# Pre-norm causal attention, then a top-2 mixture of experts with residuals

A Trainium2 kernel in Tile, and a series of changes to it. Each change is traced through the code, then its result is given.

The kernel keeps the residual stream `xr` in SBUF and runs sixteen-head causal attention over 32 steps, one per head pair j and 512-token group g. Each step makes split-precision q and k, finds row maxima in `max_unit` calls, and then walks key blocks with `scores` and `times_v` and finishes in `end_parts`. A planned list `work`, sorted by slot number, feeds a first-in queue, so the written order of projections, maxima and outputs is fixed by `plan` times and by `ensure`. After `at.close()` releases the attention pools, the second half normalises, routes each token to two of eight experts and streams nine experts (the shared one first) through double-buffered weight tiles. Pool slots and tracked dependencies order the engines.

## The reference

~~~python
import numpy as np
import jax
import jax.numpy as jnp
def _softmax(x, axis=-1):
    return jax.nn.softmax(x, axis=axis)
def _gelu(x):
    return jax.nn.gelu(x, approximate=True)
def _silu(x):
    return jax.nn.silu(x)
def _sigmoid(x):
    return jax.nn.sigmoid(x)
def _layernorm(x, axis=-1, eps=1e-05):
    m = jnp.mean(x, axis=axis, keepdims=True)
    v = jnp.var(x, axis=axis, keepdims=True)
    return (x - m) / jnp.sqrt(v + eps)
def _scatter_add(tgt, idx, src, axis=0):
    return tgt.at[idx].add(src)
def _segment_sum(src, seg, n):
    return jax.ops.segment_sum(src, seg, n)
kernel_name = 'mk_seq_preln_d1_jaxref_r8_f338ad'
def setup_inputs(seed: int=0):
    np.random.seed(seed)
    _w = jnp.asarray
    def _L0_attn_setup():
        import jax, jax.numpy as jnp
        import numpy as np
        B, S, E, H, D = (4, 256, 128, 16, 64)
        def _large_negative_number(dtype):
            return jnp.asarray(-0.7 * jnp.finfo(dtype).max, dtype=dtype)
        key = jax.random.key(seed)
        k1, k2, k3 = jax.random.split(key, 3)
        x = jax.random.normal(k1, (B, S, E), dtype=jnp.float32)
        qkv_w = jax.random.normal(k2, (E, H, 3 * D), dtype=jnp.float32) * (1.0 / np.sqrt(E))
        qkv_b = jnp.zeros((H, 3 * D), dtype=jnp.float32)
        out_w = jax.random.normal(k3, (H, D, E), dtype=jnp.float32) * (1.0 / np.sqrt(H * D))
        out_b = jnp.zeros((E,), dtype=jnp.float32)
        return {'x': x, 'qkv_w': qkv_w, 'qkv_b': qkv_b, 'out_w': out_w, 'out_b': out_b}
    _L0_attn_in = _L0_attn_setup()
    def _L0_ffn_setup():
        import jax, jax.numpy as jnp
        import numpy as np
        TOP_K = 2
        def _ffn(x, gw, uw, dw):
            return jax.nn.silu(x @ gw.T) * (x @ uw.T) @ dw.T
        key = jax.random.key(seed)
        ks = jax.random.split(key, 8)
        w = lambda k, shape: jax.random.normal(k, shape, jnp.float32) * 0.02
        return dict(x=jax.random.normal(ks[0], (4, 256, 128), jnp.float32), gate_w=w(ks[1], (8, 128)), expert_gate=w(ks[2], (8, 352, 128)), expert_up=w(ks[3], (8, 352, 128)), expert_down=w(ks[4], (8, 128, 352)), shared_gate=w(ks[5], (352, 128)), shared_up=w(ks[6], (352, 128)), shared_down=w(ks[7], (128, 352)))
    _L0_ffn_in = _L0_ffn_setup()
    _d = {'L0_attn_x': _L0_attn_in['x'], 'L0_attn_qkv_w': _L0_attn_in['qkv_w'], 'L0_attn_qkv_b': _L0_attn_in['qkv_b'], 'L0_attn_out_w': _L0_attn_in['out_w'], 'L0_attn_out_b': _L0_attn_in['out_b'], 'L0_ffn_gate_w': _L0_ffn_in['gate_w'], 'L0_ffn_expert_gate': _L0_ffn_in['expert_gate'], 'L0_ffn_expert_up': _L0_ffn_in['expert_up'], 'L0_ffn_expert_down': _L0_ffn_in['expert_down'], 'L0_ffn_shared_gate': _L0_ffn_in['shared_gate'], 'L0_ffn_shared_up': _L0_ffn_in['shared_up'], 'L0_ffn_shared_down': _L0_ffn_in['shared_down']}
    _x0 = _d['L0_attn_x']
    _d['L0_attn_x'] = jax.random.normal(jax.random.fold_in(jax.random.key(seed), 1), (1, 2048, 128), dtype=_x0.dtype)
    del _x0
    return _d
def reference(L0_attn_x, L0_attn_qkv_w, L0_attn_qkv_b, L0_attn_out_w, L0_attn_out_b, L0_ffn_gate_w, L0_ffn_expert_gate, L0_ffn_expert_up, L0_ffn_expert_down, L0_ffn_shared_gate, L0_ffn_shared_up, L0_ffn_shared_down):
    def _L0_attn_ref(x, qkv_w, qkv_b, out_w, out_b):
        import jax, jax.numpy as jnp
        import numpy as np
        B, S, E, H, D = (4, 256, 128, 16, 64)
        def _large_negative_number(dtype):
            return jnp.asarray(-0.7 * jnp.finfo(dtype).max, dtype=dtype)
        qkv = jnp.einsum('bse,ehd->bshd', x, qkv_w) + qkv_b
        q, k, v = jnp.split(qkv, 3, axis=-1)
        logits = jnp.einsum('bqhd,bkhd->bhqk', q, k)
        logits = logits / jnp.sqrt(jnp.asarray(q.shape[-1], logits.dtype))
        mask = jnp.tril(jnp.ones((q.shape[1], q.shape[1]), dtype=jnp.bool_))
        logits = jnp.where(mask, logits, _large_negative_number(logits.dtype))
        probs = jax.nn.softmax(logits, axis=-1)
        attn = jnp.einsum('bhqk,bkhd->bqhd', probs, v)
        return jnp.einsum('bqhd,hde->bqe', attn, out_w) + out_b
    def _L0_ffn_ref(x, gate_w, expert_gate, expert_up, expert_down, shared_gate, shared_up, shared_down):
        import jax, jax.numpy as jnp
        import numpy as np
        TOP_K = 2
        def _ffn(x, gw, uw, dw):
            return jax.nn.silu(x @ gw.T) * (x @ uw.T) @ dw.T
        B, S, H = x.shape
        xf = x.reshape(-1, H)
        T = xf.shape[0]
        E = expert_gate.shape[0]
        shared = _ffn(xf, shared_gate, shared_up, shared_down)
        logits = xf @ gate_w.T
        probs = jax.nn.softmax(logits, axis=-1)
        topw, topi = jax.lax.top_k(probs, TOP_K)
        topw = topw / (topw.sum(-1, keepdims=True) + 1e-20)
        comb = jnp.zeros((T, E), xf.dtype).at[jnp.arange(T)[:, None], topi].add(topw)
        def body(acc, ws):
            gw, uw, dw, wcol = ws
            return (acc + _ffn(xf, gw, uw, dw) * wcol[:, None], None)
        routed, _ = jax.lax.scan(body, jnp.zeros_like(xf), (expert_gate, expert_up, expert_down, comb.T))
        return (shared + routed).reshape(B, S, H)
    x = L0_attn_x
    x = x + _L0_attn_ref(_layernorm(x, axis=-1), L0_attn_qkv_w, L0_attn_qkv_b, L0_attn_out_w, L0_attn_out_b)
    x = x + _L0_ffn_ref(_layernorm(x, axis=-1), L0_ffn_gate_w, L0_ffn_expert_gate, L0_ffn_expert_up, L0_ffn_expert_down, L0_ffn_shared_gate, L0_ffn_shared_up, L0_ffn_shared_down)
    return x
_drawn_inputs = setup_inputs
def setup_inputs(seed=0):
    import zlib
    import numpy as np
    out = dict(_drawn_inputs(seed))
    spreads = {'L0_attn_qkv_b': (0.0, 0.1), 'L0_attn_out_b': (0.0, 0.1)}
    factors = {'L0_ffn_gate_w': 8.0,
     'L0_ffn_expert_gate': 8.0,
     'L0_ffn_expert_up': 8.0,
     'L0_ffn_expert_down': 8.0,
     'L0_ffn_shared_gate': 5.962,
     'L0_ffn_shared_up': 5.923,
     'L0_ffn_shared_down': 5.963}
    for name, (base, spread) in spreads.items():
        noise = np.random.default_rng([zlib.crc32(name.encode()), seed]).standard_normal(out[name].shape)
        drawn = base * np.exp(spread * noise) if base else spread * noise
        out[name] = jnp.asarray(drawn.astype(out[name].dtype))
    for name, factor in factors.items():
        out[name] = (out[name] * factor).astype(out[name].dtype)
    return out
~~~

## The kernel

This version passes the check below.

~~~python
from contextlib import ExitStack
import concourse.bass as bass
import concourse.tile as tile
from concourse import mybir
from concourse._compat import with_exitstack
from concourse.bass import ts
from concourse.masks import make_identity
F32 = mybir.dt.float32
F32R = mybir.dt.float32r
BF16 = mybir.dt.bfloat16
AF = mybir.ActivationFunctionType
ALU = mybir.AluOpType
AX = mybir.AxisListType
P = 128
W = 512
F32_MAX = 3.4028234663852886e38
MASKED = -0.7 * F32_MAX
LN_EPS = 1e-5
@with_exitstack
def attention_then_moe(
    ctx: ExitStack,
    tc: tile.TileContext,
    x: bass.AP,
    qkv_w: bass.AP,
    qk_b: bass.AP,
    v_b: bass.AP,
    out_w: bass.AP,
    out_b: bass.AP,
    gate_w: bass.AP,
    w_gate: bass.AP,
    w_up: bass.AP,
    w_down: bass.AP,
    out: bass.AP,
):
    nc = tc.nc
    _, S, E = x.shape
    _, _, H, D = qkv_w.shape
    F, NX, _ = w_down.shape
    NE = NX - 1
    NT = S // P
    NP = H // 2
    NG = S // W
    NB = W // P
    SCALE = 1.0 / D**0.5
    FCH = [(f0, min(P, F - f0)) for f0 in range(0, F, P)]
    NFC = len(FCH)
    x2 = x.rearrange("b (t p) e -> p (b t) e", p=P)
    out2 = out.rearrange("b (t p) e -> p (b t) e", p=P)
    const = ctx.enter_context(tc.tile_pool(name="const", bufs=1))
    small = ctx.enter_context(tc.tile_pool(name="small", bufs=3))
    xr = const.tile([P, NT, E], F32, name="xr")
    for g in range(NG):
        nc.sync.dma_start(xr[:, ts(g, NB), :], x2[:, ts(g, NB), :])
    bqk = const.tile([P, 2, NP], F32, name="bqk")
    wo = const.tile([P, NP, E], F32, name="wo")
    gwT = const.tile([E, NE], F32, name="gwT")
    bvT = const.tile([P, NP], F32, name="bvT")
    ob = const.tile([P, E], F32, name="ob")
    nc.scalar.preload_act_table_set("natural_log_exp_and_others")
    ident = const.tile([P, P], F32, name="ident")
    make_identity(nc, ident)
    ones = const.tile([P, D], F32, name="ones")
    nc.vector.memset(ones, 1.0)
    mask = const.tile([P, W], F32, name="mask")
    nc.gpsimd.memset(mask, 0.0)
    nc.gpsimd.affine_select(
        out=mask[:, W - P :],
        in_=mask[:, W - P :],
        compare_op=ALU.is_ge,
        fill=MASKED,
        base=0,
        pattern=[[-1, P]],
        channel_multiplier=1,
    )
    enum = const.tile([P, NB, NE], F32, name="enum")
    for e in range(NE):
        nc.gpsimd.memset(enum[:, :, e : e + 1], float(e - NE))
    comb = const.tile([P, NT, NE], F32, name="comb")
    psum = ctx.enter_context(tc.tile_pool(name="psum", bufs=2, space=bass.MemoryType.PSUM))
    def bank(name):
        return psum.tile([P, W], F32, tag="m", name=name)
    def layernorm(g, tag, norm):
        stats = small.tile([P, NB, 6], F32, tag="stats", name=f"stats_{tag}{g}")
        mv = small.tile([P, NB, 2], F32, tag="mv", name=f"mv_{tag}{g}")
        for t in range(NB):
            nc.vector.bn_stats(stats[:, t, :], xr[:, NB * g + t, :])
        for t in range(NB):
            nc.vector.bn_aggr(mv[:, t, :], stats[:, t, :])
        ve = small.tile([P, NB], F32, tag="ve", name=f"ve_{tag}{g}")
        nc.vector.tensor_scalar_add(ve, mv[:, :, 1], LN_EPS)
        rstd = small.tile([P, NB], F32, tag="rstd", name=f"rstd_{tag}{g}")
        nc.scalar.activation(rstd, ve, AF.Ln)
        nc.scalar.activation(rstd, rstd, AF.Exp, scale=-0.5)
        fix = small.tile([P, NB], F32, tag="fix", name=f"fix_{tag}{g}")
        nc.vector.tensor_mul(fix, rstd, rstd)
        nc.vector.tensor_mul(fix, fix, ve)
        nc.vector.tensor_scalar(fix, fix, -0.5, 1.5, ALU.mult, ALU.add)
        nc.vector.tensor_mul(rstd, rstd, fix)
        xn = norm.tile([P, NB, E], F32, tag="aT", name=f"xn_{tag}{g}", bufs=3)
        for t in range(NB):
            nc.vector.tensor_scalar(
                xn[:, t, :],
                xr[:, NB * g + t, :],
                mv[:, t, 0:1],
                rstd[:, t : t + 1],
                ALU.subtract,
                ALU.mult,
            )
        return xn
    def transposed(g, xn, tag):
        pt = bank(f"pt_{tag}{g}")
        for t in range(NB):
            nc.tensor.transpose(pt[:, ts(t, P)], xn[:, t, :], ident)
        return pt
    def route(g, zT):
        def t8(tag):
            return small.tile([P, NB, NE], F32, tag=tag, name=f"{tag}_{g}")
        def t1(tag):
            return small.tile([P, NB], F32, tag=tag, name=f"{tag}_{g}")
        def wide(t):
            return t.unsqueeze(2).to_broadcast([P, NB, NE])
        pr = bank(f"pr_{g}")
        for t in range(NB):
            nc.tensor.matmul(
                pr[:, ts(t, NE)], zT[:, ts(NB * g + t, P)], gwT, start=True, stop=True
            )
        lg = t8("lg")
        nc.vector.tensor_copy(lg.rearrange("p t e -> p (t e)"), pr[:, : NB * NE])
        def first_best(logits, k):
            best = t1(f"best{k}")
            nc.vector.tensor_reduce(best, logits, AX.X, ALU.max)
            eq = t8(f"eq{k}")
            nc.vector.tensor_tensor(eq, logits, wide(best), ALU.is_equal)
            nc.vector.tensor_mul(eq, eq, enum)
            low = t1(f"low{k}")
            nc.vector.tensor_reduce(low, eq, AX.X, ALU.min)
            hot = t8(f"hot{k}")
            nc.vector.tensor_tensor(hot, enum, wide(low), ALU.is_equal)
            return best, hot
        best, hot1 = first_best(lg, 1)
        rest = t8("rest")
        nc.vector.scalar_tensor_tensor(rest, hot1, -0.9 * F32_MAX, lg, ALU.mult, ALU.add)
        _, hot2 = first_best(rest, 2)
        nc.vector.tensor_add(hot1, hot1, hot2)
        pe = t8("pe")
        nc.vector.tensor_sub(pe, lg, wide(best))
        nc.scalar.activation(pe, pe, AF.Exp)
        tot = t1("tot")
        nc.vector.tensor_reduce(tot, pe, AX.X, ALU.add)
        nc.vector.reciprocal(tot, tot)
        nc.vector.tensor_mul(pe, pe, wide(tot))
        nc.vector.tensor_mul(pe, pe, hot1)
        top = t1("top")
        nc.vector.tensor_reduce(top, pe, AX.X, ALU.add)
        nc.vector.tensor_scalar_add(top, top, 1e-20)
        nc.vector.reciprocal(top, top)
        nc.vector.tensor_mul(comb[:, ts(g, NB), :], pe, wide(top))
    at = ExitStack()
    pool = at.enter_context(tc.tile_pool(name="attn", bufs=2))
    psp = at.enter_context(tc.tile_pool(name="psp", bufs=2, space=bass.MemoryType.PSUM))
    once = at.enter_context(tc.tile_pool(name="once", bufs=1))
    QD = 4
    raws, whls = {}, {}
    def load_w(q):
        raws[q] = pool.tile([E, 3, QD, D], F32, tag="wq", name=f"wq_{q}")
        nc.scalar.dma_start(raws[q], qkv_w[:, :, ts(q, QD), :])
    def split_w(q, engs):
        raw = raws.pop(q)
        t = pool.tile([E, 2, 3, QD, D], F32R, tag="whl", name=f"whl_{q}")
        engs[0](t[:, 0], raw)
        engs[1](t[:, 1], raw, t[:, 0].bitcast(F32))
        whls[q] = t
    load_w(0)
    nc.scalar.dma_start(bqk, qk_b)
    load_w(1)
    nc.sync.dma_start(wo, out_w.rearrange("(j two) d e -> (two d) j e", two=2))
    nc.sync.dma_start(bvT, v_b)
    nc.sync.dma_start(ob, out_b.partition_broadcast(P))
    nc.sync.dma_start(gwT, gate_w)
    xh = once.tile([E, S], F32R, name="xh")
    xl = once.tile([E, S], F32R, name="xl")
    Q = 32
    negs = []
    for r in range(2):
        neg = once.tile([P, NB, Q + 1], F32, name=f"neg{r}")
        nc.vector.memset(neg, 0.0)
        negs.append(neg)
    NK = 2 * NG - 1
    kts = []
    for r in range(NK):
        kt = once.tile([P, 4, W], F32R, name=f"kt{r}")
        for sl in (1, 3):
            nc.scalar.activation(
                kt[D : D + 1, sl, :], mask[D : D + 1, :], AF.Exp, scale=0.0
            )
        kts.append(kt)
    steps = [(j, g) for j in range(NP) for g in range(NG)]
    qts, vts = {}, {}
    made, maxed = set(), set()
    def kt_of(j, g):
        return kts[(j * NG + g) % NK]
    act = nc.scalar.activation
    up, dn = slice(0, D), slice(D, 2 * D)
    def qk_parts(s, which):
        j, g = steps[s]
        held = {}
        def low(dst, rows, hi):
            nc.vector.scalar_tensor_tensor(
                dst,
                held["pq"][rows],
                bqk[rows, which, j : j + 1],
                hi.bitcast(F32),
                ALU.add,
                ALU.subtract,
            )
        def high(dst, rows):
            act(dst, held["pq"][rows], AF.Identity, bias=bqk[rows, which, j : j + 1])
        def first():
            w = whls[2 * j // QD]
            hs = slice(2 * j % QD, 2 * j % QD + 2)
            cols = ts(g, W)
            pq = held["pq"] = bank(f"pq_{s}_{which}")
            nc.tensor.matmul(pq, w[:, 0, which, hs, :], xh[:, cols], start=True, stop=False)
            nc.tensor.matmul(pq, w[:, 0, which, hs, :], xl[:, cols], start=False, stop=False)
            nc.tensor.matmul(pq, w[:, 1, which, hs, :], xh[:, cols], start=False, stop=True)
            if which == 0:
                qts[s] = pool.tile([P, 4, W], F32R, tag="qt", name=f"qt_{s}", bufs=4)
            t = held["t"] = qts[s] if which == 0 else kt_of(j, g)
            high(t[up, 0, :], up)
            low(t[dn, 0, :] if which == 0 else t[up, 1, :], up, t[up, 0, :])
        def second():
            t = held["t"]
            high(t[dn, 2, :], dn)
            low(t[up, 2, :] if which == 0 else t[up, 3, :], dn, t[dn, 2, :])
        def third():
            t = held["t"]
            if which == 0:
                high(t[up, 1, :], up)
                high(t[up, 3, :], dn)
            else:
                high(t[dn, 0, :], up)
                high(t[up, 2, :], dn)
            made.add((s, which))
        return [(first, 571, 663), (second, 571, 663), (third, 1142, 0)]
    def v_parts(q, g):
        def half(i):
            if i == 0:
                vts[q, g] = pool.tile([P, NB, QD * D], F32, tag="vt", name=f"vt_{q}_{g}", bufs=6)
            vt, w = vts[q, g], whls[q]
            pv = bank(f"pv_{q}_{g}_{i}").rearrange("p (t c) -> p t c", t=2)
            for t in range(2):
                tok = ts(NB * g + 2 * i + t, P)
                nc.tensor.matmul(pv[:, t, :], xh[:, tok], w[:, 0, 2], start=True, stop=False)
                nc.tensor.matmul(pv[:, t, :], xh[:, tok], w[:, 1, 2], start=False, stop=False)
                nc.tensor.matmul(pv[:, t, :], xl[:, tok], w[:, 0, 2], start=False, stop=True)
            nc.scalar.copy(vt[:, 2 * i : 2 * i + 2, :], pv)
            made.add((q, g, i))
        return [(lambda i=i: half(i), 478, 0) for i in range(2)]
    mxs = {}
    def max_unit(s, b, c):
        j, g = steps[s]
        if (b, c) == (0, 0):
            mxs[s] = small.tile([P, 2, NB, NG], F32, tag="mx", name=f"mx_{s}")
        mx = mxs[s]
        last = c == g
        cw = (b + 1) * P if last else W
        for h in range(2):
            rows = slice(h * D, (h + 1) * D)
            sc = psp.tile([P, W], F32, tag="sm", name=f"sm_{s}_{b}_{c}_{h}")
            nc.tensor.matmul(
                sc[:, :cw],
                qts[s][rows, 2 * h, ts(b, P)],
                kt_of(j, c)[rows, 2 * h, :cw],
                start=True,
                stop=True,
            )
            m = mx[:, h, b, c : c + 1]
            if last:
                junk = pool.tile([P, W], BF16, tag="junk", name=f"junk_{s}_{b}_{h}")
                nc.vector.tensor_tensor_reduce(
                    out=junk[:, :cw],
                    in0=sc[:, :cw],
                    in1=mask[:, W - cw :],
                    scale=1.0,
                    scalar=-F32_MAX,
                    op0=ALU.add,
                    op1=ALU.max,
                    accum_out=m,
                )
            else:
                nc.vector.tensor_reduce(m, sc, AX.X, ALU.max)
    def max_parts(s):
        j, g = steps[s]
        def done():
            neg = negs[s % 2]
            nc.vector.tensor_reduce(
                neg[:, :, 0 : Q + 1 : Q],
                mxs.pop(s)[:, :, :, : g + 1].rearrange("p h b c -> p b h c"),
                AX.X,
                ALU.max,
                negate=True,
            )
        def turn():
            neg = negs[s % 2]
            pm = bank(f"pm_{s}")
            for b in range(NB):
                nc.tensor.transpose(pm[: Q + 1, ts(b, P)], neg[:, b, :], ident)
            for h in range(2):
                nc.scalar.copy(qts[s][D : D + 1, 2 * h + 1, :], pm[Q * h : Q * h + 1, :])
            maxed.add(s)
        return [(done, 0, 100), (turn, 956, 0)]
    accs, probs, avs = {}, {}, {}
    def order_of(g):
        return [NB * g + t for t in range(NB)] + list(range(NB * g))
    def scores(s, i):
        j, g = steps[s]
        kb = order_of(g)[i]
        q0 = max(0, kb - NB * g) * P
        kt, kc = kt_of(j, kb // NB), ts(kb % NB, P)
        qt = qts[s]
        p = pool.tile(
            [P, 2, W], F32, tag="acc" if i == 0 else "p", name=f"p_{s}_{i}", bufs=2 if i == 0 else 4
        )
        for h in range(2):
            st = psp.tile([P, W], F32, tag="st", name=f"st_{s}_{i}_{h}")
            nc.tensor.matmul(
                st[:, q0:], kt[:, 2 * h, kc], qt[:, 2 * h, q0:], start=True, stop=False
            )
            nc.tensor.matmul(
                st[:, q0:],
                kt[: D + 1, 2 * h + 1, kc],
                qt[: D + 1, 2 * h + 1, q0:],
                start=False,
                stop=True,
            )
            nc.scalar.activation(p[:, h, q0:], st[:, q0:], AF.Exp, scale=SCALE)
        if kb >= NB * g:
            d = p[:, :, q0 : q0 + P]
            nc.gpsimd.affine_select(
                out=d,
                in_=d,
                compare_op=ALU.is_ge,
                fill=0.0,
                base=0,
                pattern=[[0, 2], [1, P]],
                channel_multiplier=-1,
            )
        probs[s, i] = p
        if i == 0:
            accs[s] = p
    def times_v(s, i):
        j, g = steps[s]
        kb = order_of(g)[i]
        n = len(order_of(g))
        q0 = max(0, kb - NB * g) * P
        if i == 0:
            avs[s] = psp.tile([P, W], F32, tag="av", name=f"av_{s}")
        av, p = avs[s], probs.pop((s, i))
        vt = vts[2 * j // QD, kb // NB]
        for h in range(2):
            c0 = (2 * j % QD + h) * D
            nc.tensor.matmul(
                av[h * D : (h + 1) * D, q0:],
                vt[:, kb % NB, c0 : c0 + D],
                p[:, h, q0:],
                start=(i == 0),
                stop=(i == n - 1),
            )
        if i > 0:
            acc = accs[s]
            nc.gpsimd.tensor_add(acc[:, 0, q0:], acc[:, 0, q0:], p[:, 0, q0:])
            eng = nc.gpsimd if i % 2 and i < n - 2 else nc.vector
            eng.tensor_add(acc[:, 1, q0:], acc[:, 1, q0:], p[:, 1, q0:])
    def end_parts(s):
        j, g = steps[s]
        held = {}
        def total():
            acc = accs.pop(s)
            bc = held["bc"] = bank(f"bc_{s}")
            for h in range(2):
                nc.tensor.matmul(
                    bc[h * D : (h + 1) * D, :], ones, acc[:, h, :], start=True, stop=True
                )
            r = held["r"] = pool.tile([P, W], F32, tag="aT", name=f"r_{s}", bufs=3)
            act(r, bc, AF.Ln)
            act(r, r, AF.Exp, scale=-1.0)
        def divide():
            bc, r = held["bc"], held["r"]
            u = pool.tile([P, W], F32, tag="u", name=f"u_{s}", bufs=1)
            nc.vector.tensor_mul(u, bc, r)
            nc.vector.scalar_tensor_tensor(u, u, 2.0, r, ALU.subtract, ALU.mult)
            aT = held["aT"] = pool.tile([P, W], F32, tag="aT", name=f"aT_{s}", bufs=3)
            nc.vector.scalar_tensor_tensor(aT, avs.pop(s), -1.0, u, ALU.mult, ALU.mult)
        def project():
            aT = held["aT"]
            po = bank(f"po_{s}")
            for b in range(NB):
                nc.tensor.matmul(
                    po[:, ts(b, P)], aT[:, ts(b, P)], wo[:, j, :], start=True, stop=True
                )
            nc.vector.tensor_add(
                xr[:, ts(g, NB), :], xr[:, ts(g, NB), :], po.rearrange("p (b e) -> p b e", b=NB)
            )
        return [(total, 998, 0), (divide, 0, 1850), (project, 0, 602)]
    def tokens(g):
        xn = layernorm(g, "a", pool)
        pt = transposed(g, xn, "a")
        nc.scalar.copy(xh[:, ts(g, W)], pt)
        nc.vector.tensor_sub(xl[:, ts(g, W)], pt, xh[:, ts(g, W)].bitcast(F32))
    def bias():
        pb = bank("pb")
        for j in range(NP):
            if j % 4 == 0:
                bvw = pool.tile([P, 4, P], F32, tag="aT", name=f"bvw_{j}", bufs=3)
                nc.vector.tensor_copy(bvw, bvT[:, j : j + 4].unsqueeze(2).to_broadcast([P, 4, P]))
            nc.tensor.matmul(
                pb[:, :E], bvw[:, j % 4, :], wo[:, j, :], start=(j == 0), stop=(j == NP - 1)
            )
        nc.vector.tensor_add(ob, ob, pb[:, :E])
        for g in range(NG):
            nc.gpsimd.tensor_add(
                xr[:, ts(g, NB), :], xr[:, ts(g, NB), :], ob.unsqueeze(1).to_broadcast([P, NB, E])
            )
    def at_once(parts):
        for f, _, _ in parts:
            f()
    slots = [(s, i) for s, (j, g) in enumerate(steps) for i in range(NB * (g + 1))]
    LAG = 2
    first = {}
    for t, (s, i) in enumerate(slots):
        first.setdefault(s, t)
    LEAD = 18.0
    units = [(s, b, c) for s, (j, g) in enumerate(steps) for b in range(NB) for c in range(g + 1)]
    unit_slot, k, done_m, done_s = {}, 0, 0.0, 0.0
    unit_at = {}
    for t in range(-1, len(slots)):
        lead = 2.5 if t < 0 else min(LEAD, 8 + 0.5 * t)
        while k < len(units):
            s, b, c = units[k]
            w = (b + 1) / NB if c == steps[s][1] else 1.0
            if done_m + w > done_s + lead + 1e-6:
                break
            done_m += w
            unit_slot[units[k]] = t
            unit_at.setdefault(t, []).append(units[k])
            k += 1
        if t >= 0:
            i = slots[t][1]
            done_s += (NB - i) / NB if i < NB else 1.0
    assert k == len(units)
    work = []
    def plan(t, parts):
        work.append((t, len(work), parts))
    for s, (j, g) in enumerate(steps):
        t0 = min(unit_slot[s, 0, 0], first[s])
        tl = unit_slot[s, NB - 1, g]
        if t0 >= 0 and (j, g) not in ((0, 0), (0, 1)):
            plan(t0 - 4, [*qk_parts(s, 0), *qk_parts(s, 1)])
        if tl >= 0:
            plan(tl + 1, max_parts(s))
        if 2 * j % QD == 0 and (j, g) not in ((0, 0), (0, 1)):
            plan(first[s] - 5 if g < 2 else max(first[s] - 8, first[s - g] + 3), v_parts(2 * j // QD, g))
        plan(first[s] + NB * (g + 1) - 1 + LAG + 1, end_parts(s))
    for q in range(1, H // QD):
        t = first[NG * (q - 1) * QD // 2]
        engs = (nc.gpsimd.tensor_copy, nc.gpsimd.tensor_sub)
        plan(t + 8, [(lambda q=q: split_w(q, engs), 0, 0)])
        if q + 1 < H // QD:
            plan(t + 9, [(lambda q=q: load_w(q + 1), 0, 0)])
    for g in range(2, NG):
        plan(-99, [(lambda g=g: tokens(g), 478, 3000)])
    plan(2, [(bias, 0, 1200)])
    work.sort(key=lambda w: (w[0], w[1]))
    tokens(0)
    split_w(0, (nc.scalar.copy, nc.vector.tensor_sub))
    at_once(qk_parts(0, 0) + qk_parts(0, 1))
    for u in unit_at.get(-1, []):
        max_unit(*u)
    at_once(max_parts(0))
    at_once(v_parts(0, 0))
    tokens(1)
    at_once(qk_parts(1, 0) + qk_parts(1, 1))
    at_once(v_parts(0, 1))
    A_ROOM, V_ROOM = 1200, 1500
    queue = []
    def run_next():
        f, ca, cv = queue.pop(0)
        f()
        return ca, cv
    def ensure(ready):
        while not ready():
            if not queue:
                queue.extend(work.pop(0)[2])
            run_next()
    for t in range(len(slots) + LAG + 12):
        if t < len(slots):
            s, i = slots[t]
            ensure(lambda: s in maxed)
            scores(s, i)
        a_room, v_room = A_ROOM, V_ROOM
        for u in unit_at.get(t, []):
            ensure(lambda: (u[0], 0) in made and (u[0], 1) in made)
            max_unit(*u)
        while work and work[0][0] <= t:
            queue.extend(work.pop(0)[2])
        while queue:
            _, ca, cv = queue[0]
            if (ca > a_room or cv > v_room) and (a_room, v_room) != (A_ROOM, V_ROOM):
                break
            run_next()
            a_room, v_room = a_room - ca, v_room - cv
        if 0 <= t - LAG < len(slots):
            s, i = slots[t - LAG]
            j, g = steps[s]
            ensure(lambda: (2 * j // QD, order_of(g)[i] // NB, 1) in made)
            times_v(s, i)
    assert not work and not queue
    at.close()
    ffn = ctx.enter_context(tc.tile_pool(name="ffn", bufs=2))
    psf = ctx.enter_context(tc.tile_pool(name="psf", bufs=2, space=bass.MemoryType.PSUM))
    wst = ctx.enter_context(tc.tile_pool(name="wst", bufs=2))
    zT = ffn.tile([E, S], F32, name="zT", bufs=1)
    zh = ffn.tile([E, S], F32R, name="zh", bufs=1)
    zl = ffn.tile([E, S], F32R, name="zl", bufs=1)
    for g in range(NG):
        xn = layernorm(g, "m", ffn)
        pt = transposed(g, xn, "m")
        cols = ts(g, W)
        nc.scalar.copy(zT[:, cols], pt)
        nc.scalar.copy(zh[:, cols], pt)
        nc.vector.tensor_sub(zl[:, cols], pt, zh[:, cols].bitcast(F32))
        route(g, zT)
    def weights(e):
        raw = wst.tile([E, 2, F], F32, tag="raw", name=f"raw_{e}")
        nc.sync.dma_start(raw[:, 0, :], w_gate[:, e, :])
        nc.sync.dma_start(raw[:, 1, :], w_up[:, e, :])
        wd = wst.tile([P, NFC, E], F32, tag="wd", name=f"wd_{e}")
        for c, (f0, fn) in enumerate(FCH):
            nc.sync.dma_start(wd[:fn, c, :], w_down[f0 : f0 + fn, e, :])
        eh = wst.tile([E, 2, F], F32R, tag="eh", name=f"eh_{e}")
        el = wst.tile([E, 2, F], F32R, tag="el", name=f"el_{e}")
        nc.gpsimd.tensor_copy(eh, raw)
        nc.gpsimd.tensor_sub(el, raw, eh.bitcast(F32))
        return eh, el, wd
    def hidden(g, e, eh, el):
        h = ffn.tile([P, NFC, W], F32, tag="h", name=f"h_{g}_{e}")
        cols = ts(g, W)
        for c, (f0, fn) in enumerate(FCH):
            pgu = []
            for k in range(2):
                pk = psf.tile([P, W], F32, tag=f"pgu{k}", name=f"pgu{k}_{g}_{e}_{c}")
                wgh, wgl = eh[:, k, f0 : f0 + fn], el[:, k, f0 : f0 + fn]
                nc.tensor.matmul(pk[:fn], wgh, zh[:, cols], start=True, stop=False)
                nc.tensor.matmul(pk[:fn], wgh, zl[:, cols], start=False, stop=False)
                nc.tensor.matmul(pk[:fn], wgl, zh[:, cols], start=False, stop=True)
                pgu.append(pk)
            sg = ffn.tile([P, W], F32, tag="sg", name=f"sg_{g}_{e}_{c}", bufs=3)
            nc.scalar.activation(sg[:fn], pgu[0][:fn], AF.Silu)
            nc.vector.tensor_mul(h[:fn, c, :], sg[:fn], pgu[1][:fn])
        return h
    def down(g, e, h, wd):
        py = psf.tile([P, NB, E], F32, tag="py", name=f"py_{g}_{e}")
        for t in range(NB):
            for c, (f0, fn) in enumerate(FCH):
                nc.tensor.matmul(
                    py[:, t, :],
                    h[:fn, c, ts(t, P)],
                    wd[:fn, c, :],
                    start=(c == 0),
                    stop=(c == NFC - 1),
                )
        if e == NE:
            nc.vector.tensor_add(xr[:, ts(g, NB), :], xr[:, ts(g, NB), :], py)
        else:
            for t in range(NB):
                b = NB * g + t
                nc.vector.scalar_tensor_tensor(
                    xr[:, b, :], py[:, t, :], comb[:, b, e : e + 1], xr[:, b, :], ALU.mult, ALU.add
                )
    experts = [NE, *range(NE)]
    order = [(e, g) for e in experts for g in range(NG)]
    held = None
    ws = {experts[0]: weights(experts[0])}
    for n, (e, g) in enumerate([*order, (None, None)]):
        now = None
        if e is not None:
            if g == 0:
                k = experts.index(e)
                if k + 1 < NX:
                    ws[experts[k + 1]] = weights(experts[k + 1])
            eh, el, wd = ws[e]
            now = (g, e, hidden(g, e, eh, el), wd)
        if held is not None:
            down(*held)
            if held[1] == experts[-1]:
                hg = held[0]
                nc.sync.dma_start(out2[:, ts(hg, NB), :], xr[:, ts(hg, NB), :])
        held = now
def _laid_out(a):
    import numpy as _np
    E, H, D3 = a["L0_attn_qkv_w"].shape
    D = D3 // 3
    b = a["L0_attn_qkv_b"].reshape(H // 2, 2, 3, D)
    def with_shared(experts, shared):
        return _np.concatenate([a[experts], a[shared][None]])
    return {
        "x": a["L0_attn_x"],
        "qkv_w": a["L0_attn_qkv_w"].reshape(E, H, 3, D).transpose(0, 2, 1, 3),
        "qk_b": b[:, :, :2].transpose(1, 3, 2, 0).reshape(2 * D, 2, H // 2),
        "v_b": b[:, :, 2].transpose(1, 2, 0).reshape(2 * D, H // 2),
        "out_w": a["L0_attn_out_w"],
        "out_b": a["L0_attn_out_b"],
        "gate_w": a["L0_ffn_gate_w"].transpose(1, 0),
        "w_gate": with_shared("L0_ffn_expert_gate", "L0_ffn_shared_gate").transpose(2, 0, 1),
        "w_up": with_shared("L0_ffn_expert_up", "L0_ffn_shared_up").transpose(2, 0, 1),
        "w_down": with_shared("L0_ffn_expert_down", "L0_ffn_shared_down").transpose(2, 0, 1),
    }
_OUTS = [((1, 2048, 128), "float32")]
def kernel(**inputs):
    import numpy as _np
    import concourse.bacc as _bacc
    import concourse.tile as _tile
    from concourse import mybir as _mybir
    from concourse.bass_utils import run_bass_kernel_spmd as _run
    nc = _bacc.Bacc("TRN2", target_bir_lowering=False, num_devices=1)
    arrays, args = {}, []
    for name, a in _laid_out({k: _np.asarray(v) for k, v in inputs.items()}).items():
        a = _np.ascontiguousarray(a)
        arrays[f"in_{name}_dram"] = a
        args.append(
            nc.dram_tensor(
                f"in_{name}_dram", a.shape, _mybir.dt.from_np(a.dtype), kind="ExternalInput"
            ).ap()
        )
    for i, (shape, dtype) in enumerate(_OUTS):
        dt = _mybir.dt.from_np(_np.dtype(dtype))
        args.append(nc.dram_tensor(f"out_{i}_dram", shape, dt, kind="ExternalOutput").ap())
    with _tile.TileContext(nc) as tc:
        attention_then_moe(tc, *args)
    r = _run(nc, [arrays], core_ids=[0])
    got = tuple(r.results[0][f"out_{i}_dram"] for i in range(len(_OUTS)))
    return got[0]
~~~

## The check

Each version is built for the chip and then run in the instruction-level simulator with its race detector on. The run must end, and the outputs must be finite and agree with the reference within bounds. A version can fail by a data race (a PSUM bank conflict among them), a semaphore race, a deadlock, NaN or inf, wrong values, a read of memory that it has not written, or a refusal by the build. The simulator fills memory that was never written with NaN and refuses most reads of bytes that still belong to an earlier tile. Tile gives a tile its slot at its first write; tiles of one tag take their slots in the order in which the code first writes them, while other ready work may be reordered; a deadlock over slots is found when the kernel is built.

## Change 1, to the kernel above

This one passes the check and is taken as given; some later changes start from it.

~~~diff
--- before.py
+++ after.py
@@ -422,13 +422,19 @@
                 xr[:, ts(g, NB), :], xr[:, ts(g, NB), :], ob.unsqueeze(1).to_broadcast([P, NB, E])
             )
     def at_once(parts):
-        for f, _, _ in parts:
-            f()
+        for part in parts:
+            if part:
+                part[0]()
     slots = [(s, i) for s, (j, g) in enumerate(steps) for i in range(NB * (g + 1))]
     LAG = 2
+    CUT = 128
     first = {}
     for t, (s, i) in enumerate(slots):
         first.setdefault(s, t)
+    def share(s, i):
+        g = steps[s][1]
+        d = order_of(g)[i] - NB * g
+        return (NB - d) / NB if d >= 0 else 1.0
     LEAD = 18.0
     units = [(s, b, c) for s, (j, g) in enumerate(steps) for b in range(NB) for c in range(g + 1)]
     unit_slot, k, done_m, done_s = {}, 0, 0.0, 0.0
@@ -445,9 +451,13 @@
             unit_at.setdefault(t, []).append(units[k])
             k += 1
         if t >= 0:
-            i = slots[t][1]
-            done_s += (NB - i) / NB if i < NB else 1.0
+            done_s += share(*slots[t])
     assert k == len(units)
+    pieces = {}
+    def split_part(q, i):
+        if i == 0:
+            pieces[q] = split_w(q, (nc.scalar.copy, nc.gpsimd.tensor_sub))
+        pieces[q][i]()
     work = []
     def plan(t, parts):
         work.append((t, len(work), parts))
~~~

## Change 2, to the kernel above

~~~diff
--- before.py
+++ after.py
@@ -319,7 +319,7 @@
         kt, kc = kt_of(j, kb // NB), ts(kb % NB, P)
         qt = qts[s]
         p = pool.tile(
-            [P, 2, W], F32, tag="acc" if i == 0 else "p", name=f"p_{s}_{i}", bufs=2 if i == 0 else 4
+            [P, 2, W], F32, tag="acc" if i == 0 else "p", name=f"p_{s}_{i}", bufs=3 if i == 0 else 5
         )
         for h in range(2):
             st = psp.tile([P, W], F32, tag="st", name=f"st_{s}_{i}_{h}")
@@ -355,7 +355,7 @@
         q0 = max(0, kb - NB * g) * P
         if i == 0:
             avs[s] = psp.tile([P, W], F32, tag="av", name=f"av_{s}")
-        av, p = avs[s], probs.pop((s, i))
+        av, p = avs[s], probs[s, i]
         vt = vts[2 * j // QD, kb // NB]
         for h in range(2):
             c0 = (2 * j % QD + h) * D
~~~

The change raises the acc tag from two to three slots and the p tag from four to five, and times_v now reads probs without removing the entry. Two things are to be checked: whether the attn pool with these slots fits in SBUF beside const, small and once, and whether each p tile's slot is released after its last access although probs keeps the entry.

const holds `xr` (8 KiB per partition), `wo` (4), `mask` (2) and smaller tiles, 16 KiB together. The tags of small total 1,440 bytes at three slots each, 4.2 KiB. attn now has wq 2 × 3, whl 2 × 6, qt 4 × 8, vt 6 × 4, junk 2 × 1, acc 3 × 4, p 5 × 4, aT 3 × 2 and u 2, which is 116 KiB. once needs 8 each for `xh` and `xl`, seven `kt` tiles of 8, and two `neg` tiles of 544 bytes with padding: 73.06 KiB.

All four pools are open together until `at.close()`, and their sum is 209.3 KiB. The Trainium skill's SBUF page gives about 208 KiB usable per partition. With the other three placed, at most 71.8 KiB is left for once.

At the second place, a tile's release depends on the instructions that access it. The last on p are the `tensor_add` calls in `times_v`, and an entry kept in `probs` adds none, so these slots rotate. The pool once still cannot be placed, and the build stops.

Verdict: the build refuses it.

Result: the version was refused by the build.

~~~text
ValueError: Not enough space for pool "once" with 73.0625 kb per partition, max_allocated=0 in MemoryType.SB. There was 71.625 kb per partition left
  Pool allocated at kernel.py:161
  line 639, in kernel: attention_then_moe(tc, *args)
~~~

## Change 3, to the kernel above

~~~diff
--- before.py
+++ after.py
@@ -434,7 +434,7 @@
     unit_slot, k, done_m, done_s = {}, 0, 0.0, 0.0
     unit_at = {}
     for t in range(-1, len(slots)):
-        lead = 2.5 if t < 0 else min(LEAD, 8 + 0.5 * t)
+        lead = 2.5 if t < 0 else min(LEAD, 6 + 0.6 * t)
         while k < len(units):
             s, b, c = units[k]
             w = (b + 1) / NB if c == steps[s][1] else 1.0
@@ -468,7 +468,7 @@
         if q + 1 < H // QD:
             plan(t + 9, [(lambda q=q: load_w(q + 1), 0, 0)])
     for g in range(2, NG):
-        plan(-99, [(lambda g=g: tokens(g), 478, 3000)])
+        plan(-1, [(lambda g=g: tokens(g), 478, 3000)])
     plan(2, [(bias, 0, 1200)])
     work.sort(key=lambda w: (w[0], w[1]))
     tokens(0)
~~~

The change alters the early lead of the max units to 6 + 0.6 * t and plans tokens for groups two and three at -1 instead of -99. Two things are to be checked: whether tokens(g) writes xh and xl before any qk_parts or v_parts reads those columns, and whether every max_unit of a step is issued before that step's max_parts.

Step 0's units weigh 2.5 and are taken at t = -1. For t = 0 to 3, `done_s` is 0, 1, 1.75 and 2.25, so `done_s + lead` is 6, 7.6, 8.95 and 10.05. Step 1's units bring `done_m` to 9.0 and unit (2, 0, 0) brings it to 10.0, so that unit falls in t = 3. Then `plan(t0 - 4, ...)` records step 2's `qk_parts` at -1, the time now given to `tokens(2)`. The sort's second key is `len(work)` at planning, and the loop over steps runs before the loop over tokens, so `qk_parts` stands first.

At t = 0 the queue takes both entries in that order. `first()` reads `xh[:, cols]` for columns 1024 to 1535, while only `tokens(0)` and `tokens(1)` have written `xh`, columns 0 to 1023. No earlier write exists for this matmul to wait on; a chip would also use stale bytes.

At the second place the last units of steps 1, 2 and 3 fall in t = 3, 11 and 21, before `first` of 4, 12 and 24, so it holds. The read of unwritten `xh` decides.

Verdict: it reads memory that it has not written, or goes out of bounds.

Result: the version read memory that it had not written, or went out of bounds.

~~~text
RuntimeError: Attempt to read data for sbuf tensor xh_115 (id: 19) accessed memory that's uninitialized
~~~

## Change 4, on top of change 1

~~~diff
--- before.py
+++ after.py
@@ -167,9 +167,11 @@
     def split_w(q, engs):
         raw = raws.pop(q)
         t = pool.tile([E, 2, 3, QD, D], F32R, tag="whl", name=f"whl_{q}")
-        engs[0](t[:, 0], raw)
-        engs[1](t[:, 1], raw, t[:, 0].bitcast(F32))
         whls[q] = t
+        return [lambda i=i: piece(raw, t, i, engs) for i in range(3)]
+    def piece(raw, t, i, engs):
+        engs[0](t[:, 0, i], raw[:, i])
+        engs[1](t[:, 1, i], raw[:, i], t[:, 0, i].bitcast(F32))
     load_w(0)
     nc.scalar.dma_start(bqk, qk_b)
     load_w(1)
@@ -311,7 +313,7 @@
         return [(done, 0, 100), (turn, 956, 0)]
     accs, probs, avs = {}, {}, {}
     def order_of(g):
-        return [NB * g + t for t in range(NB)] + list(range(NB * g))
+        return [k for t in range(NB) for k in (NB * g + t, *range(t * g, (t + 1) * g))]
     def scores(s, i):
         j, g = steps[s]
         kb = order_of(g)[i]
@@ -319,7 +321,7 @@
         kt, kc = kt_of(j, kb // NB), ts(kb % NB, P)
         qt = qts[s]
         p = pool.tile(
-            [P, 2, W], F32, tag="acc" if i == 0 else "p", name=f"p_{s}_{i}", bufs=2 if i == 0 else 4
+            [P, 2, W], F32, tag="acc" if i == 0 else "p", name=f"p_{s}_{i}", bufs=3 if i == 0 else 5
         )
         for h in range(2):
             st = psp.tile([P, W], F32, tag="st", name=f"st_{s}_{i}_{h}")
@@ -355,7 +357,7 @@
         q0 = max(0, kb - NB * g) * P
         if i == 0:
             avs[s] = psp.tile([P, W], F32, tag="av", name=f"av_{s}")
-        av, p = avs[s], probs.pop((s, i))
+        av, p = avs[s], probs[s, i]
         vt = vts[2 * j // QD, kb // NB]
         for h in range(2):
             c0 = (2 * j % QD + h) * D
@@ -366,11 +368,21 @@
                 start=(i == 0),
                 stop=(i == n - 1),
             )
+    def add_up(s, i):
+        g = steps[s][1]
+        q0 = max(0, order_of(g)[i] - NB * g) * P
+        p = probs.pop((s, i))
         if i > 0:
             acc = accs[s]
-            nc.gpsimd.tensor_add(acc[:, 0, q0:], acc[:, 0, q0:], p[:, 0, q0:])
-            eng = nc.gpsimd if i % 2 and i < n - 2 else nc.vector
-            eng.tensor_add(acc[:, 1, q0:], acc[:, 1, q0:], p[:, 1, q0:])
+            af, pf = (x.rearrange("p h q -> p (h q)") for x in (acc, p))
+            cut = W + CUT
+            for eng, a0, a1 in (
+                (nc.gpsimd, q0, W),
+                (nc.gpsimd, W + q0, max(W + q0, cut)),
+                (nc.vector, max(W + q0, cut), 2 * W),
+            ):
+                if a0 < a1:
+                    eng.tensor_add(af[:, a0:a1], af[:, a0:a1], pf[:, a0:a1])
     def end_parts(s):
         j, g = steps[s]
         held = {}
@@ -422,9 +434,8 @@
                 xr[:, ts(g, NB), :], xr[:, ts(g, NB), :], ob.unsqueeze(1).to_broadcast([P, NB, E])
             )
     def at_once(parts):
-        for part in parts:
-            if part:
-                part[0]()
+        for f, _, _ in parts:
+            f()
     slots = [(s, i) for s, (j, g) in enumerate(steps) for i in range(NB * (g + 1))]
     LAG = 2
     CUT = 128
@@ -456,7 +467,7 @@
     pieces = {}
     def split_part(q, i):
         if i == 0:
-            pieces[q] = split_w(q, (nc.scalar.copy, nc.gpsimd.tensor_sub))
+            pieces[q] = split_w(q, (nc.gpsimd.tensor_copy, nc.gpsimd.tensor_sub))
         pieces[q][i]()
     work = []
     def plan(t, parts):
@@ -470,19 +481,20 @@
             plan(tl + 1, max_parts(s))
         if 2 * j % QD == 0 and (j, g) not in ((0, 0), (0, 1)):
             plan(first[s] - 5 if g < 2 else max(first[s] - 8, first[s - g] + 3), v_parts(2 * j // QD, g))
-        plan(first[s] + NB * (g + 1) - 1 + LAG + 1, end_parts(s))
+        plan(first[s] + NB * (g + 1) - 1 + LAG + 2, end_parts(s))
     for q in range(1, H // QD):
         t = first[NG * (q - 1) * QD // 2]
-        engs = (nc.gpsimd.tensor_copy, nc.gpsimd.tensor_sub)
-        plan(t + 8, [(lambda q=q: split_w(q, engs), 0, 0)])
+        for i in range(3):
+            plan(t + 26 + 4 * i, [(lambda q=q, i=i: split_part(q, i), 0, 0)])
         if q + 1 < H // QD:
-            plan(t + 9, [(lambda q=q: load_w(q + 1), 0, 0)])
+            plan(t + 36, [(lambda q=q: load_w(q + 1), 0, 0)])
     for g in range(2, NG):
         plan(-99, [(lambda g=g: tokens(g), 478, 3000)])
     plan(2, [(bias, 0, 1200)])
     work.sort(key=lambda w: (w[0], w[1]))
     tokens(0)
-    split_w(0, (nc.scalar.copy, nc.vector.tensor_sub))
+    for f in split_w(0, (nc.scalar.copy, nc.vector.tensor_sub)):
+        f()
     at_once(qk_parts(0, 0) + qk_parts(0, 1))
     for u in unit_at.get(-1, []):
         max_unit(*u)
@@ -524,6 +536,8 @@
             j, g = steps[s]
             ensure(lambda: (2 * j // QD, order_of(g)[i] // NB, 1) in made)
             times_v(s, i)
+        if 0 <= t - LAG - 1 < len(slots):
+            add_up(*slots[t - LAG - 1])
     assert not work and not queue
     at.close()
     ffn = ctx.enter_context(tc.tile_pool(name="ffn", bufs=2))
@@ -645,7 +659,7 @@
     for i, (shape, dtype) in enumerate(_OUTS):
         dt = _mybir.dt.from_np(_np.dtype(dtype))
         args.append(nc.dram_tensor(f"out_{i}_dram", shape, dt, kind="ExternalOutput").ap())
-    with _tile.TileContext(nc) as tc:
+    with _tile.TileContext(nc, linearize=True) as tc:
         attention_then_moe(tc, *args)
     r = _run(nc, [arrays], core_ids=[0])
     got = tuple(r.results[0][f"out_{i}_dram"] for i in range(len(_OUTS)))
~~~

The change splits weights in pieces, interleaves order_of, moves the accumulation into a later add_up, enlarges the acc and p tags, and builds with linearize=True. Two things are to be checked: whether the attn pool, with two wq slots kept, fits in SBUF beside the other open pools, and whether in linearized order weights finds a free wd slot before the down that releases it.

`load_w` names no `bufs`, so wq keeps attn's two slots of 3 KiB. With acc at three and p at five slots of 4 KiB, attn needs 6 + 12 for weights, 32 for qt, 24 for vt, 2 for junk, 12 + 20 for acc and p, 6 for aT and 2 for u: 116 KiB. const takes 16 KiB and small 4.2, and once needs 73.06 for `xh`, `xl`, seven `kt` and two `neg`. The sum is 209.3 KiB against the 208 usable that the Trainium skill's SBUF page states. once finds at most 71.8 KiB and cannot be placed.

The second place holds a fault too. At `g == 0` of expert e, `weights` for the next expert is written before `down(*held)` for (3, e-1). wst has two wd slots, held by e-1 and e. In linear order the new wd DMA waits for a `down` that stands behind it, a circle with no free slot.

The space for once is refused inside `attention_then_moe`, whereas slots are scheduled when the `TileContext` exits, so the space fault is met first and the build ends there.

Verdict: the build refuses it.

Result: the version was refused by the build.

~~~text
ValueError: Not enough space for pool "once" with 73.0625 kb per partition, max_allocated=0 in MemoryType.SB. There was 71.625 kb per partition left
  Pool allocated at kernel.py:161
  line 663, in kernel: attention_then_moe(tc, *args)
~~~

## Change 5, on top of change 1

This one passes the check and is taken as given; a later change starts from it.

~~~diff
--- before.py
+++ after.py
@@ -162,17 +162,18 @@
     QD = 4
     raws, whls = {}, {}
     def load_w(q):
-        raws[q] = pool.tile([E, 3, QD, D], F32, tag="wq", name=f"wq_{q}")
+        raws[q] = pool.tile([E, 3, QD, D], F32, tag="wq", name=f"wq_{q}", bufs=1)
         nc.scalar.dma_start(raws[q], qkv_w[:, :, ts(q, QD), :])
     def split_w(q, engs):
         raw = raws.pop(q)
         t = pool.tile([E, 2, 3, QD, D], F32R, tag="whl", name=f"whl_{q}")
-        engs[0](t[:, 0], raw)
-        engs[1](t[:, 1], raw, t[:, 0].bitcast(F32))
         whls[q] = t
+        return [lambda i=i: piece(raw, t, i, engs) for i in range(3)]
+    def piece(raw, t, i, engs):
+        engs[0](t[:, 0, i], raw[:, i])
+        engs[1](t[:, 1, i], raw[:, i], t[:, 0, i].bitcast(F32))
     load_w(0)
     nc.scalar.dma_start(bqk, qk_b)
-    load_w(1)
     nc.sync.dma_start(wo, out_w.rearrange("(j two) d e -> (two d) j e", two=2))
     nc.sync.dma_start(bvT, v_b)
     nc.sync.dma_start(ob, out_b.partition_broadcast(P))
@@ -311,7 +312,7 @@
         return [(done, 0, 100), (turn, 956, 0)]
     accs, probs, avs = {}, {}, {}
     def order_of(g):
-        return [NB * g + t for t in range(NB)] + list(range(NB * g))
+        return [k for t in range(NB) for k in (NB * g + t, *range(t * g, (t + 1) * g))]
     def scores(s, i):
         j, g = steps[s]
         kb = order_of(g)[i]
@@ -319,7 +320,7 @@
         kt, kc = kt_of(j, kb // NB), ts(kb % NB, P)
         qt = qts[s]
         p = pool.tile(
-            [P, 2, W], F32, tag="acc" if i == 0 else "p", name=f"p_{s}_{i}", bufs=2 if i == 0 else 4
+            [P, 2, W], F32, tag="acc" if i == 0 else "p", name=f"p_{s}_{i}", bufs=3 if i == 0 else 5
         )
         for h in range(2):
             st = psp.tile([P, W], F32, tag="st", name=f"st_{s}_{i}_{h}")
@@ -355,7 +356,7 @@
         q0 = max(0, kb - NB * g) * P
         if i == 0:
             avs[s] = psp.tile([P, W], F32, tag="av", name=f"av_{s}")
-        av, p = avs[s], probs.pop((s, i))
+        av, p = avs[s], probs[s, i]
         vt = vts[2 * j // QD, kb // NB]
         for h in range(2):
             c0 = (2 * j % QD + h) * D
@@ -366,11 +367,21 @@
                 start=(i == 0),
                 stop=(i == n - 1),
             )
+    def add_up(s, i):
+        g = steps[s][1]
+        q0 = max(0, order_of(g)[i] - NB * g) * P
+        p = probs.pop((s, i))
         if i > 0:
             acc = accs[s]
-            nc.gpsimd.tensor_add(acc[:, 0, q0:], acc[:, 0, q0:], p[:, 0, q0:])
-            eng = nc.gpsimd if i % 2 and i < n - 2 else nc.vector
-            eng.tensor_add(acc[:, 1, q0:], acc[:, 1, q0:], p[:, 1, q0:])
+            af, pf = (x.rearrange("p h q -> p (h q)") for x in (acc, p))
+            cut = W + CUT
+            for eng, a0, a1 in (
+                (nc.gpsimd, q0, W),
+                (nc.gpsimd, W + q0, max(W + q0, cut)),
+                (nc.vector, max(W + q0, cut), 2 * W),
+            ):
+                if a0 < a1:
+                    eng.tensor_add(af[:, a0:a1], af[:, a0:a1], pf[:, a0:a1])
     def end_parts(s):
         j, g = steps[s]
         held = {}
@@ -422,9 +433,8 @@
                 xr[:, ts(g, NB), :], xr[:, ts(g, NB), :], ob.unsqueeze(1).to_broadcast([P, NB, E])
             )
     def at_once(parts):
-        for part in parts:
-            if part:
-                part[0]()
+        for f, _, _ in parts:
+            f()
     slots = [(s, i) for s, (j, g) in enumerate(steps) for i in range(NB * (g + 1))]
     LAG = 2
     CUT = 128
@@ -456,7 +466,7 @@
     pieces = {}
     def split_part(q, i):
         if i == 0:
-            pieces[q] = split_w(q, (nc.scalar.copy, nc.gpsimd.tensor_sub))
+            pieces[q] = split_w(q, (nc.gpsimd.tensor_copy, nc.gpsimd.tensor_sub))
         pieces[q][i]()
     work = []
     def plan(t, parts):
@@ -470,19 +480,21 @@
             plan(tl + 1, max_parts(s))
         if 2 * j % QD == 0 and (j, g) not in ((0, 0), (0, 1)):
             plan(first[s] - 5 if g < 2 else max(first[s] - 8, first[s - g] + 3), v_parts(2 * j // QD, g))
-        plan(first[s] + NB * (g + 1) - 1 + LAG + 1, end_parts(s))
+        plan(first[s] + NB * (g + 1) - 1 + LAG + 2, end_parts(s))
     for q in range(1, H // QD):
         t = first[NG * (q - 1) * QD // 2]
-        engs = (nc.gpsimd.tensor_copy, nc.gpsimd.tensor_sub)
-        plan(t + 8, [(lambda q=q: split_w(q, engs), 0, 0)])
+        for i in range(3):
+            plan(t + 26 + 4 * i, [(lambda q=q, i=i: split_part(q, i), 0, 0)])
         if q + 1 < H // QD:
-            plan(t + 9, [(lambda q=q: load_w(q + 1), 0, 0)])
+            plan(t + 36, [(lambda q=q: load_w(q + 1), 0, 0)])
     for g in range(2, NG):
         plan(-99, [(lambda g=g: tokens(g), 478, 3000)])
     plan(2, [(bias, 0, 1200)])
     work.sort(key=lambda w: (w[0], w[1]))
     tokens(0)
-    split_w(0, (nc.scalar.copy, nc.vector.tensor_sub))
+    for f in split_w(0, (nc.scalar.copy, nc.vector.tensor_sub)):
+        f()
+    load_w(1)
     at_once(qk_parts(0, 0) + qk_parts(0, 1))
     for u in unit_at.get(-1, []):
         max_unit(*u)
@@ -524,6 +536,8 @@
             j, g = steps[s]
             ensure(lambda: (2 * j // QD, order_of(g)[i] // NB, 1) in made)
             times_v(s, i)
+        if 0 <= t - LAG - 1 < len(slots):
+            add_up(*slots[t - LAG - 1])
     assert not work and not queue
     at.close()
     ffn = ctx.enter_context(tc.tile_pool(name="ffn", bufs=2))
@@ -594,7 +608,7 @@
     for n, (e, g) in enumerate([*order, (None, None)]):
         now = None
         if e is not None:
-            if g == 0:
+            if g == 1:
                 k = experts.index(e)
                 if k + 1 < NX:
                     ws[experts[k + 1]] = weights(experts[k + 1])
@@ -645,7 +659,7 @@
     for i, (shape, dtype) in enumerate(_OUTS):
         dt = _mybir.dt.from_np(_np.dtype(dtype))
         args.append(nc.dram_tensor(f"out_{i}_dram", shape, dt, kind="ExternalOutput").ap())
-    with _tile.TileContext(nc) as tc:
+    with _tile.TileContext(nc, linearize=True) as tc:
         attention_then_moe(tc, *args)
     r = _run(nc, [arrays], core_ids=[0])
     got = tuple(r.results[0][f"out_{i}_dram"] for i in range(len(_OUTS)))
~~~

## Change 6, on top of change 5

~~~diff
--- before.py
+++ after.py
@@ -12,6 +12,7 @@
 ALU = mybir.AluOpType
 AX = mybir.AxisListType
 P = 128
+ORDER = 0
 W = 512
 F32_MAX = 3.4028234663852886e38
 MASKED = -0.7 * F32_MAX
@@ -309,7 +310,7 @@
             for h in range(2):
                 nc.scalar.copy(qts[s][D : D + 1, 2 * h + 1, :], pm[Q * h : Q * h + 1, :])
             maxed.add(s)
-        return [(done, 0, 100), (turn, 956, 0)]
+        return [(done, 0, 100), None, (turn, 956, 0)]
     accs, probs, avs = {}, {}, {}
     def order_of(g):
         return [k for t in range(NB) for k in (NB * g + t, *range(t * g, (t + 1) * g))]
@@ -412,7 +413,7 @@
             nc.vector.tensor_add(
                 xr[:, ts(g, NB), :], xr[:, ts(g, NB), :], po.rearrange("p (b e) -> p b e", b=NB)
             )
-        return [(total, 998, 0), (divide, 0, 1850), (project, 0, 602)]
+        return [(total, 998, 0), None, (divide, 0, 1850), None, (project, 0, 602)]
     def tokens(g):
         xn = layernorm(g, "a", pool)
         pt = transposed(g, xn, "a")
@@ -433,8 +434,9 @@
                 xr[:, ts(g, NB), :], xr[:, ts(g, NB), :], ob.unsqueeze(1).to_broadcast([P, NB, E])
             )
     def at_once(parts):
-        for f, _, _ in parts:
-            f()
+        for part in parts:
+            if part:
+                part[0]()
     slots = [(s, i) for s, (j, g) in enumerate(steps) for i in range(NB * (g + 1))]
     LAG = 2
     CUT = 128
@@ -466,7 +468,7 @@
     pieces = {}
     def split_part(q, i):
         if i == 0:
-            pieces[q] = split_w(q, (nc.gpsimd.tensor_copy, nc.gpsimd.tensor_sub))
+            pieces[q] = split_w(q, (nc.scalar.copy, nc.gpsimd.tensor_sub))
         pieces[q][i]()
     work = []
     def plan(t, parts):
@@ -484,13 +486,14 @@
     for q in range(1, H // QD):
         t = first[NG * (q - 1) * QD // 2]
         for i in range(3):
-            plan(t + 26 + 4 * i, [(lambda q=q, i=i: split_part(q, i), 0, 0)])
+            plan(t + 26 + 4 * i, [(lambda q=q, i=i: split_part(q, i), 400, 0)])
         if q + 1 < H // QD:
             plan(t + 36, [(lambda q=q: load_w(q + 1), 0, 0)])
     for g in range(2, NG):
         plan(-99, [(lambda g=g: tokens(g), 478, 3000)])
     plan(2, [(bias, 0, 1200)])
-    work.sort(key=lambda w: (w[0], w[1]))
+    work.sort(key=lambda w: w[:2])
+    work = [(t, n, parts) for n, (t, _, parts) in enumerate(work)]
     tokens(0)
     for f in split_w(0, (nc.scalar.copy, nc.vector.tensor_sub)):
         f()
@@ -506,13 +509,21 @@
     A_ROOM, V_ROOM = 1200, 1500
     queue = []
     def run_next():
-        f, ca, cv = queue.pop(0)
+        f, ca, cv = queue.pop(0)[2]
         f()
         return ca, cv
+    def take(t):
+        _, n, parts = work.pop(0)
+        for part in parts:
+            if part:
+                queue.append((t, n, part))
+            else:
+                t += 1
+        queue.sort(key=lambda x: x[:2])
     def ensure(ready):
         while not ready():
             if not queue:
-                queue.extend(work.pop(0)[2])
+                take(0)
             run_next()
     for t in range(len(slots) + LAG + 12):
         if t < len(slots):
@@ -524,9 +535,9 @@
             ensure(lambda: (u[0], 0) in made and (u[0], 1) in made)
             max_unit(*u)
         while work and work[0][0] <= t:
-            queue.extend(work.pop(0)[2])
-        while queue:
-            _, ca, cv = queue[0]
+            take(t)
+        while queue and queue[0][0] <= t:
+            _, ca, cv = queue[0][2]
             if (ca > a_room or cv > v_room) and (a_room, v_room) != (A_ROOM, V_ROOM):
                 break
             run_next()
@@ -608,7 +619,7 @@
     for n, (e, g) in enumerate([*order, (None, None)]):
         now = None
         if e is not None:
-            if g == 1:
+            if g == 0:
                 k = experts.index(e)
                 if k + 1 < NX:
                     ws[experts[k + 1]] = weights(experts[k + 1])
@@ -659,7 +670,7 @@
     for i, (shape, dtype) in enumerate(_OUTS):
         dt = _mybir.dt.from_np(_np.dtype(dtype))
         args.append(nc.dram_tensor(f"out_{i}_dram", shape, dt, kind="ExternalOutput").ap())
-    with _tile.TileContext(nc, linearize=True) as tc:
+    with _tile.TileContext(nc) as tc:
         attention_then_moe(tc, *args)
     r = _run(nc, [arrays], core_ids=[0])
     got = tuple(r.results[0][f"out_{i}_dram"] for i in range(len(_OUTS)))
~~~

The change gives queued parts a time and order, lets None delay the next part by one slot, moves weight copies to nc.scalar, returns the weights prefetch to g == 0 and drops linearize. Two things are to be checked: whether the two m slots suffice while bc is held from total to divide, and whether the scheduler can place down(e-1) before the weights writes needing its wd slot.

`bc` takes an m bank in `total` and is last read by `nc.vector.tensor_mul(u, bc, r)` in `divide`. `take` gives `total` the key (t, n) and `divide` (t + 1, n), and the queue is sorted by key. The three parts of one `qk_parts` half lie side by side under one key, and later entries sort behind them, so a `pq` is written and fully read before another m tile begins. `pv`, `pm` and `po` each live within one part. `divide` also sorts before the next step's `total`. So `bc` holds one bank and a single short-lived tile the other; two suffice.

At (e, 0) `weights` for the next expert is written before `down(*held)` with held (3, e-1), while e-1 and e hold both wd slots. The build no longer keeps linear order, so the wd DMAs wait and ready work passes them. That `down` needs `h` from the pass before, wd of e-1, `comb`, a py bank and `xr`; `hidden(0, e)` between them reads `eh` and `el` of e. None of these comes from the waiting `weights` call, so the slot is released and the DMAs follow.

Verdict: it passes the check.

Result: the version passed the check.

## Change 7, to the kernel above

~~~diff
--- before.py
+++ after.py
@@ -434,7 +434,7 @@
     unit_slot, k, done_m, done_s = {}, 0, 0.0, 0.0
     unit_at = {}
     for t in range(-1, len(slots)):
-        lead = 2.5 if t < 0 else min(LEAD, 8 + 0.5 * t)
+        lead = 2.5 if t < 0 else min(LEAD, 6 + 0.6 * t)
         while k < len(units):
             s, b, c = units[k]
             w = (b + 1) / NB if c == steps[s][1] else 1.0
~~~

The change alters only the early lead of the max units, from 8 + 0.5 * t to 6 + 0.6 * t, up to the same LEAD. Two things are to be checked: whether every max_unit of a step is issued before ensure can run that step's max_parts for scores, and whether tokens(2) and tokens(3) still precede the qk_parts that read their columns of xh and xl.

A step's slots and its units have the same weight, 2.5 + 4g. At t = 3, before step 1's first slot, the limit is 2.25 + 7.8 = 10.05 against the 9.0 needed. At t = 11 it is 8 + 12.6 = 20.6 against 19.5, and at t = 23 it is 18.5 + 18 = 36.5 against 34. Both formulas reach 18 at t = 20, and from there a step needs at most 1 + 14.5 = 15.5 of lead. So every step's last unit has tl below `first[s]`, and `max_parts` is planned at tl + 1. `ensure` takes entries in sorted order up to the one it wants, so it reaches `max_parts` only after iteration tl has written all of that step's units.

`tokens(2)` and `tokens(3)` keep time -99. Unit (2, 0, 0) moves to t = 3, so step 2's `qk_parts` is planned at -1; unit (3, 0, 0) falls in t = 11, so step 3's is planned at 7. The sort places both tokens entries ahead, and the queue is popped from the front. Columns 1024 to 2047 of `xh` and `xl` are written before those matmuls read them.

Verdict: it passes the check.

Result: the version passed the check.

## Change 8, to the kernel above

~~~diff
--- before.py
+++ after.py
@@ -12,6 +12,7 @@
 ALU = mybir.AluOpType
 AX = mybir.AxisListType
 P = 128
+ORDER = 0
 W = 512
 F32_MAX = 3.4028234663852886e38
 MASKED = -0.7 * F32_MAX
@@ -162,7 +163,7 @@
     QD = 4
     raws, whls = {}, {}
     def load_w(q):
-        raws[q] = pool.tile([E, 3, QD, D], F32, tag="wq", name=f"wq_{q}")
+        raws[q] = pool.tile([E, 3, QD, D], F32, tag="wq", name=f"wq_{q}", bufs=1)
         nc.scalar.dma_start(raws[q], qkv_w[:, :, ts(q, QD), :])
     def split_w(q, engs):
         raw = raws.pop(q)
~~~

The change gives the wq tag one slot instead of the pool's two and adds an unused constant ORDER. Two things are to be checked: whether the DMA of load_w(1), written before split_w(0), can be scheduled after the reads that release wq_0, and whether each later load_w(q + 1) comes after split_w(q) has read its tile.

`load_w(1)` is written before `split_w(0, ...)`, and both wq tiles now share one slot of 3 KiB. A tile takes its slot at its first write, here the DMA, so the DMA into wq_1 waits until wq_0 is released. The readers of wq_0 are `nc.scalar.copy` and `nc.vector.tensor_sub` in `split_w(0, ...)`. They need the first DMA and a whl slot, and both whl slots are free; neither reads wq_1. The build keeps no linear order, so this ready work is placed ahead of the waiting DMA, even on the scalar queue that carries both. The release follows, and wq_1 gets the slot.

For q = 1, 2 and 3, t is 0, 80 and 160. `split_w(1)` is planned at 8 and `load_w(2)` at 9, `split_w(2)` at 88 and `load_w(3)` at 89, and `split_w(3)` at 168. `work` is sorted by time and the queue is popped from its front, so each load is written after the gpsimd copy and subtraction that read the previous tile. `ORDER` is a constant that emits no instruction, so one slot serves all four loads.

Verdict: it passes the check.

Result: the version passed the check.
